# A change to a kernel

A Trainium2 kernel in raw Bass. Each change is traced through the code before it is run; then its result is given, and at the end why.

## The inputs

From the reference program:

~~~python
kernel_name = 'mk_xattn_ffn_d2_seqx_r8_37a8e2'
~~~

The reference program's inputs, by name, type and shape:

~~~text
x: float32 [16, 56, 256]
ctx_1024: float32 [16, 1500, 128]
L0_xattn_Wq: float32 [256, 256]
L0_xattn_bq: float32 [256]
L0_xattn_Wk: float32 [128, 256]
L0_xattn_bk: float32 [256]
L0_xattn_Wv: float32 [128, 256]
L0_xattn_bv: float32 [256]
L0_xattn_Wkv_dca: float32 [128, 512]
L0_xattn_bkv_dca: float32 [512]
L0_xattn_qn_w: float32 [16]
L0_xattn_qn_b: float32 [16]
L0_xattn_kn_w: float32 [16]
L0_xattn_kn_b: float32 [16]
L0_xattn_kn_dca_w: float32 [16]
L0_xattn_kn_dca_b: float32 [16]
L0_xattn_Wo: float32 [256, 256]
L0_xattn_bo: float32 [256]
L0_ffn_input_ids: int32 [4, 128]
L0_ffn_gate_w: float32 [16, 256]
L0_ffn_gate_b: float32 [16]
L0_ffn_W1: float32 [16, 176, 256]
L0_ffn_W3: float32 [16, 176, 256]
L0_ffn_W2: float32 [16, 256, 176]
L0_ffn_Ws1: float32 [176, 256]
L0_ffn_Ws3: float32 [176, 256]
L0_ffn_Ws2: float32 [256, 176]
L1_xattn_Wq: float32 [256, 2048]
L1_xattn_Wk: float32 [128, 2048]
L1_xattn_Wv: float32 [128, 2048]
L1_xattn_Wo: float32 [2048, 256]
L1_xattn_gq: float32 [128]
L1_xattn_gk: float32 [128]
L1_ffn_w_gate: float32 [832, 256]
L1_ffn_w_up: float32 [832, 256]
L1_ffn_w_down: float32 [256, 832]
~~~

## The kernel

This version passes the check below. Parts that the changes do not touch are left out, as marked.

~~~python
from contextlib import ExitStack
import numpy as np
import concourse.bass as bass
from concourse import mybir
F32 = mybir.dt.float32
BF16 = mybir.dt.bfloat16
F32R = mybir.dt.float32r
U32 = mybir.dt.uint32
ALU = mybir.AluOpType
ACT = mybir.ActivationFunctionType
X = mybir.AxisListType.X
P = 128
B, NQ, D = 16, 56, 256
C, H = 128, 16
HQ = H * NQ
HALF = HQ // 2
# ... lines 17 to 20 left out
T = B * NQ
# ... lines 22 to 24 left out
FT = 7
# ... lines 26 to 30 left out
RING = 4
# ... lines 32 to 36 left out
def first_splits(nc, g, ctx):
    sb = lambda n, s, d=F32: ctx.enter_context(nc.sbuf_tensor(f"n_{n}", s, d))
    N = lambda n: g.sem(f"n_{n}")
# ... lines 40 to 81 left out
def phase_keys(nc, g):
    with ExitStack() as ctx:
        sb = lambda n, s, d=F32: ctx.enter_context(nc.sbuf_tensor(f"n_{n}", s, d))
        N = lambda n: g.sem(f"n_{n}")
# ... lines 86 to 191 left out
        def _(pe):
            pe.wait_ge(w_split, 2)
            def step(b, i, pair):
                if held(b):
                    pe.wait_ge(y_split, b + 1)
                def squared_heads(j, s):
                    n, unit = rows1(j), 2 * (NK * b + j) + s
# ... lines 199 to 201 left out
                    for c in range(0, 1024, 512):
                        cols = slice(1024 * s + c, 1024 * s + c + 512)
# ... lines 204 to 231 left out
        def _(act):
# ... lines 233 to 235 left out
            def step(b, i, pair):
                for j in range(NK):
                    def squares(s):
                        n, unit = rows1(j), 2 * (NK * b + j) + s
# ... lines 240 to 275 left out
        def _(dve):
# ... lines 277 to 286 left out
            def step(b, i, pair):
                for j in range(NK):
                    def sums(s):
                        n, unit = rows1(j), 2 * (NK * b + j) + s
# ... lines 291 to 319 left out
def phase_layernorm(nc, g, name):
    with ExitStack() as ctx:
        sb = lambda n, s, d=F32: ctx.enter_context(nc.sbuf_tensor(f"{name}_{n}", s, d))
        st, mv, rs = sb("st", [TT, NT, 6]), sb("mv", [TT, NT, 2]), sb("rs", [TT, NT])
        ps = [ctx.enter_context(nc.psum_tensor(f"{name}_ps{i}", [P, 512], F32)) for i in range(4)]
        stats, xn_ready = g.sem(f"{name}_stats"), g.sem(f"{name}_xn_ready")
        std = [g.sem(f"{name}_std{half}") for half in range(2)]
        tr, copied = g.sem(f"{name}_tr"), g.sem(f"{name}_copied")
# ... lines 328 to 331 left out
        def _(dve):
# ... lines 333 to 340 left out
            for half in range(2):
# ... lines 342 to 344 left out
                for t in range(HT * half, HT * half + HT):
                    dve.tensor_scalar(g.xn[:, t, :], g.x[:, t, :], mv[:, t, 0:1], rs[:, t:t + 1],
                                      ALU.subtract, ALU.mult).then_inc(xn_ready, 1)
            for n in range(0, 4, 2):
                dve.wait_ge(tr, n + 1)
                dve.tensor_copy(g.xnT[:, 0, n // 2 * HALF:(n // 2 + 1) * HALF], ps[n][:, 0:HALF]).then_inc(copied, 1)
        @block.scalar
        def _(act):
# ... lines 353 to 355 left out
            for n in range(1, 4, 2):
                act.wait_ge(tr, n + 1)
                act.activation(g.xnT[:, 1, n // 2 * HALF:(n // 2 + 1) * HALF], ps[n][:, 0:HALF], ACT.Copy).then_inc(copied, 1)
# ... lines 359 to 367 left out
def phase_queries0(nc, g):
    with ExitStack() as ctx:
        sb = lambda n, s, d=F32: ctx.enter_context(nc.sbuf_tensor(f"q0_{n}", s, d))
        S = lambda n: g.sem(f"q0_{n}")
# ... lines 372 to 380 left out
        eps_set, qw_ready, d_psum, high, split, stored = [
# ... lines 382 to 386 left out
        def _(sp):
            sp.dma_start(wqa[:, :, :], g.a["L0_Wq"]).then_inc(in_done, 16)
            sp.dma_start(g.cols[:, :, :], g.a["cols0"]).then_inc(in_done, 16)
            sp.dma_start(dif[:, :], g.a["dif"]).then_inc(in_done, 16)
            load_splits(sp, g)
            for half in range(2):
                sp.wait_ge(split, half + 1)
                for n in range(2 * half, 2 * half + 2):
                    sp.dma_start(g.qcdram[:, :, n, :].rearrange("b p q -> p b q"),
                                 q4[:, n, :].bitcast(F32).rearrange("p (b q) -> p b q", b=B)).then_inc(stored, 16)
            sp.wait_ge(stored, 64)
# ... lines 398 to 423 left out
        def _(act):
            for half in range(2):
                act.wait_ge(c_psum, half + 1)
                act.activation(v2(sq[half]), ps[2 + half][:, :, 0:HALF], ACT.Square).then_inc(sq_ready, 1)
# ... lines 428 to 433 left out
            for half in range(2):
                act.wait_ge(d_psum, half + 1)
                act.activation(v2n(half, 0), ps[2 + half][:, :, 0:HALF], ACT.Copy).then_inc(high, 1)
        @block.vector
        def _(dve):
# ... lines 439 to 444 left out
            for half in range(2):
                dve.wait_ge(sq_ready, half + 1)
                dve.tensor_copy(v2(qc[half]), ps[2 + half][:, :, 0:HALF]).then_inc(c_ready, 1)
# ... lines 448 to 465 left out
def phase_dca(nc, g):
    NKD = B * DCA
    GB = 4
    with ExitStack() as ctx:
        sb = lambda n, s, d=F32: ctx.enter_context(nc.sbuf_tensor(f"d_{n}", s, d))
        S = lambda n: g.sem(f"d_{n}")
# ... lines 472 to 561 left out
        def _(act):
# ... lines 563 to 570 left out
            for n in range(G):
# ... lines 572 to 576 left out
                act.activation(f(pT[n % 2]), pt[:, 0:2 * GB * NQ], ACT.Copy).then_inc(pT_ready, 1)
                act.wait_ge(o_psum, n + 1)
                act.activation(g.od[:, :, n * GB * NQ:(n + 1) * GB * NQ],
                               po[n % 2][:, 0:2 * GB * NQ].rearrange("p (a n) -> p a n", a=2), ACT.Copy).then_inc(o_ready, 1)
# ... lines 581 to 587 left out
        def _(dve):
# ... lines 589 to 612 left out
            for half in range(2):
                dve.tensor_scalar(kT[:, half, :], pt[:, half * NKD:(half + 1) * NKD], g.cols[:, half, 4:5], HD0 ** -0.5,
# ... lines 615 to 623 left out
            def shift(n):
# ... lines 625 to 630 left out
                dve.tensor_tensor(p3(n), s3, along(smax[n % 2][:, :]), ALU.subtract).then_inc(s_ready, 1)
# ... lines 632 to 645 left out
def query_weights(nc, g, ctx):
    sb = lambda n, s, d=F32: ctx.enter_context(nc.sbuf_tensor(f"q1_{n}", s, d))
    g.wq = [sb(f"wq{i}", [P, 2, HC * HD1]) for i in range(2)]
    g.wqh, g.wql = [[sb(f"{n}{i}", [P, 2, HC * HD1], F32R) for i in range(2)] for n in ("wqh", "wql")]
    g.wq_in = [g.sem(f"q1_wq_in{i}") for i in range(2)]
    g.wq_high, g.wq_split = g.sem("q1_wq_high"), g.sem("q1_wq_split")
def load_wq(sp, g, c):
    sp.dma_start(g.wq[c % 2][:, :, :], g.a["L1_Wq"][c]).then_inc(g.wq_in[c % 2], 16)
def split_wq(pool, g, c):
    w, high, low = g.wq[c % 2][:, :, :], g.wqh[c % 2][:, :, :], g.wql[c % 2][:, :, :]
    pool.wait_ge(g.wq_in[c % 2], 16 * (c // 2) + 16)
    pool.tensor_tensor(high, w, g.ones[:, 0:1].unsqueeze(1).broadcast_to([P, 2, HC * HD1]), ALU.mult).then_inc(g.wq_high, 1)
    pool.wait_ge(g.wq_high, c + 1)
    pool.tensor_tensor(low, w, high, ALU.subtract).then_inc(g.wq_split, 1)
# ... lines 660 to 665 stand in the diff
        scale, eps = sb("scale", [P, 3]), sb("eps", [P, 1])
        xh, xl = sb("xh", [P, 2, T], F32R), sb("xl", [P, 2, T], F32R)
        wk = [sb(f"wk{i}", [P, HC, C]) for i in range(2)]
# ... lines 669 to 676 stand in the diff
        po = [ctx.enter_context(nc.psum_tensor(f"q1_po{i}", [P, 512], F32)) for i in range(2)]
        sc_in, wk_in, sc_ready = S("sc_in"), [S("wk_in0"), S("wk_in1")], S("sc_ready")
        x_high, x_split = S("x_high"), S("x_split")
        wk_scaled, wk_high, wk_split = S("wk_scaled"), S("wk_high"), S("wk_split")
# ... lines 681 to 687 stand in the diff
        def piece(u):
            v = u - BACK
            return (v, v // NT, v % NT // 2, v % 2) if v >= 0 else None
# ... lines 691 to 693 left out
        def _(sp):
# ... lines 695 to 702 left out
                load_wq(sp, g, c)
                sp.wait_ge(wk_split, c - 1)
                load_wk(sp, c)
# ... lines 706 to 716 stand in the diff
                if c >= 2:
                    pool.wait_ge(q_psum, NT * (c - 1))
                split_wq(pool, g, c)
            def key_weights_of(c):
                pool.wait_ge(wk_scaled, c + 1)
                if c >= 2:
                    pool.wait_ge(out_psum, NT * (c - 1))
                pool.tensor_tensor(wkh[c % 2][:, :, :], wk[c % 2][:, :, :], g.ones[:, 0:1].unsqueeze(1).broadcast_to([P, HC, C]),
                                   ALU.mult).then_inc(wk_high, 1)
                pool.wait_ge(wk_high, c + 1)
# ... lines 727 to 737 stand in the diff
            query_weights_of(2)
            low_outputs(0)
            query_weights_of(3)
            low_outputs(1)
            key_weights_of(2)
            low_outputs(2)
            low_outputs(3)
            key_weights_of(3)
            for n in range(4, NG):
                low_outputs(n)
        @block.tensor
        def _(pe):
            def project(u):
# ... lines 751 to 757 left out
                cols = slice(t * TT, (t + 1) * TT)
                for k in range(2):
                    high, low = xh[:, k, cols], xl[:, k, cols]
# ... lines 761 to 772 left out
            def back(v, c, h, half):
# ... lines 774 to 776 left out
                if v >= 2:
                    pe.wait_ge(copied, 2 * v - 2)
                high, low = v2(qh[c % 2], half)[:, h, :], v2(ql[c % 2], half)[:, h, :]
                dst = po[v % 2][:, 0:HALF]
                pe.matmul(dst, wkh[c % 2][:, h, :], high, start=True, stop=False)
                pe.matmul(dst, wkh[c % 2][:, h, :], low, start=False, stop=False)
                pe.matmul(dst, wkl[c % 2][:, h, :], high, start=False, stop=True).then_inc(out_psum, 1)
            for u in range(UNITS + BACK):
# ... lines 785 to 788 left out
                if piece(u):
                    back(*piece(u))
        @block.scalar
        def _(act):
            for half in range(2):
                act.activation(v2(xh, half), v2(g.xnT, half), ACT.Copy).then_inc(x_high, 1)
# ... lines 795 to 804 left out
            def high(u):
                c, t = u // NT, u % NT
                act.wait_ge(qT_psum, u + 1)
                if t == 0 and c >= 2:
                    act.wait_ge(out_psum, NT * (c - 1))
                act.activation(qh[c % 2][:, :, t * TT:(t + 1) * TT],
                               tp[u % 2][:, 0:HC * TT].rearrange("p (h n) -> p h n", h=HC), ACT.Copy).then_inc(q_high, 1)
# ... lines 812 to 825 stand in the diff
                if 0 <= u - 1 < UNITS:
                    root(u - 1)
                if u < UNITS:
                    square(u)
                if piece(u):
                    out(*piece(u))
        @block.vector
        def _(dve):
            for half in range(2):
                dve.wait_ge(x_high, half + 1)
                dve.tensor_tensor(v2(xl, half), v2(g.xnT, half), v2(xh, half), ALU.subtract).then_inc(x_split, 1)
# ... lines 837 to 850 left out
            def low(u):
                c, t = u // NT, u % NT
                dve.wait_ge(q_high, u + 1)
                cols = slice(t * TT, (t + 1) * TT)
                dve.tensor_tensor(ql[c % 2][:, :, cols], tp[u % 2][:, 0:HC * TT].rearrange("p (h n) -> p h n", h=HC),
                                  qh[c % 2][:, :, cols], ALU.subtract).then_inc(q_low, 1)
# ... lines 857 to 861 left out
                    dve.wait_ge(sc_ready, 2)
                dve.wait_ge(wk_in[c % 2], 16 * (c // 2) + 16)
                dve.tensor_scalar(wk[c % 2][:, :, :], wk[c % 2][:, :, :], scale[:, 2:3], None, ALU.mult).then_inc(wk_scaled, 1)
# ... lines 865 to 871 stand in the diff
                if 0 <= u - HL < UNITS:
                    low(u - HL)
                if u < UNITS:
                    sums(u)
                if u < UNITS and u % NT == 3:
# ... lines 877 to 882 stand in the diff
    g.y1 = [sb(f"y1{i}", [P, NK, C + 1]) for i in range(2)]
    g.Qh, g.Ql = [sb(f"{n}0", [P, HQ], F32R) for n in ("Qh", "Ql")]
    g.ys_in, g.y1_in = [[g.sem(f"a1_{n}_in{i}") for i in range(2)] for n in ("ys", "y1")]
    g.q_stored = [g.sem(f"q1_stored{i}") for i in range(2)]
def output_weights(nc, g, ctx):
    sb = lambda n, s: ctx.enter_context(nc.sbuf_tensor(f"p1_{n}", s, F32))
    g.S0, g.M = sb("S0", [P, NK, HQ]), sb("M", [P, H, D])
    for m, n in ((g.yh, "yh"), (g.yl, "yl")):
        m.append(ctx.enter_context(nc.sbuf_tensor(f"a1_{n}1", [P, SEQ], F32R)))
# ... lines 892 to 897 stand in the diff
    sp.dma_start(g.y1[i][0:KR1, NK - 1, 0:C],
                 g.a["ctx"][b, (NK - 1) * P:SEQ, :]).then_inc(g.y1_in[i], 16)
# ... lines 900 to 906 left out
def phase_attention1(nc, g):
    rows = lambda j: P if j < NK - 1 else KR1
# ... lines 909 to 920 stand in the diff
        sb = lambda n, s, d=F32: ctx.enter_context(nc.sbuf_tensor(f"a1_{n}", s, d))
        two = lambda n, s, d=F32: [sb(f"{n}{i}", s, d) for i in range(2)]
        yh, yl, y1, ys_in, y1_in = g.yh, g.yl, g.y1, g.ys_in, g.y1_in
        mb2, Qh, Ql = sb("mb2", [P, HQ]), [g.Qh, sb("Qh1", [P, HQ], F32R)], [g.Ql, sb("Ql1", [P, HQ], F32R)]
        S = [g.S0, sb("S1", [P, NK, HQ])]
        mx, mb = two("mx", [P, HQ]), sb("mb", [P, HQ])
        mcol, diag, ones = sb("mcol", [P, FT]), sb("diag", [P, HQ], F32R), sb("ones", [P, P], F32R)
        rden, on, oT = sb("rden", [P, FT]), sb("on", [P, FT, C]), sb("oT", [P, HQ])
        ring = [ctx.enter_context(nc.psum_tensor(f"a1_ring{i}", [P, 512], F32)) for i in range(RING)]
        tb = ctx.enter_context(nc.psum_tensor(f"a1_tb", [P, 512], F32))
        ob = [ctx.enter_context(nc.psum_tensor(f"a1_ob{i}", [P, 512], F32)) for i in range(3)]
        N = lambda n: g.sem(f"a1_{n}")
        one_set = N("one_set")
        s_ready, s_scaled, mx_ready = N("s_ready"), N("s_scaled"), N("mx_ready")
        mT_ready, mT_taken, diag_ready = N("mT_ready"), N("mT_taken"), N("diag_ready")
# ... lines 936 to 942 stand in the diff
        from_ = lambda b, least: not isinstance(b, int) or b >= least
        by_act = lambda unit: sum(2 * j + 1 <= unit for j in ACT_HALF)
# ... lines 945 to 953 left out
        def _(sp):
            def load_next(b, i):
                if from_(b, 2):
                    sp.wait_ge(s_ready, SC * (b - 1))
                load_split(sp, g, b, i)
                sp.dma_start(Qh[i][:, :].bitcast(F32), g.qhdram[b]).then_inc(ys_in[i], 16)
                sp.dma_start(Ql[i][:, :].bitcast(F32), g.qldram[b]).then_inc(ys_in[i], 16)
# ... lines 961 to 963 left out
            for i in range(2):
                sp.wait_ge(g.q_stored[i], 16 * NG)
# ... lines 966 to 974 left out
            refill(B - 2, 0)
            refill(B - 1, 1)
# ... lines 977 to 983 stand in the diff
                def scores(j):
                    n = rows(j)
                    if j == 0:
# ... lines 987 to 1002 stand in the diff
                                pe.wait_ge(s_scaled, SC * b + unit + 1 - (by_act(unit) if first else 0))
                        cols = slice(half * HALF, (half + 1) * HALF)
                        dst = ring[r][0:n, 0:HALF]
                        high, low = yh[i][:, j * P:j * P + n], yl[i][:, j * P:j * P + n]
                        pe.matmul(dst, high, Qh[i][:, cols], start=True, stop=False)
                        pe.matmul(dst, high, Ql[i][:, cols], start=False, stop=False)
                        mm = pe.matmul(dst, low, Qh[i][:, cols], start=False, stop=True)
                        mm.then_inc(s_ready, 1)
                def output(bb, j, k_):
                    n = rows(j)
                    pe.wait_ge(p_ready, NK * bb + j + 1)
                    for k, (lo, hi) in enumerate(OI):
                        for q in range(lo, hi):
                            mm = pe.matmul(ob[k][:, (q - lo) * (C + 1):(q - lo + 1) * (C + 1)],
                                           S[k_][0:n, j, q * P:(q + 1) * P], y1[k_][0:n, j, :],
# ... lines 1018 to 1020 left out
                def maxima(k):
                    if k:
                        pe.wait_ge(mT_taken, 2 * (b - 1) + 1)
                    else:
                        pe.wait_ge(mx_ready, NK * b)
                        if from_(b, 3):
                            pe.wait_ge(oT_copied, 2 * (b - 2))
# ... lines 1028 to 1031 left out
                def spread():
                    if isinstance(b, int) and b == 1:
                        pe.wait_ge(one_set, 3)
# ... lines 1035 to 1042 stand in the diff
                    pe.wait_ge(on_ready, 3 * (b - 1))
                    if k:
                        pe.wait_ge(oT_copied, 2 * (b - 2) + 1)
                    else:
                        pe.wait_ge(mT_taken, 2 * b if back else 2 * B)
                    for q in range(lo, hi):
                        mm = pe.transpose(tb[:, (q - lo) * P:(q - lo + 1) * P], on[:, q, :], g.ident[:, :])
                    mm.then_inc(oT_ready, 1)
                def weights(lo, hi):
                    for m in range(lo, hi):
                        if m == 0:
                            pe.wait_ge(g.wo_in, 16)
                            pe.wait_ge(g.wv_in, 16)
                        if m >= 3:
                            pe.wait_ge(m_copied, m - 2)
                        for k in range(2):
                            mm = pe.matmul(ob[m % 3][:, k * D:(k + 1) * D], g.wv[:, 2 * m + k, :], g.M[:, 2 * m + k, :],
                                           start=True, stop=True)
                        mm.then_inc(m_psum, 1)
                for j in range(NK):
                    if front:
                        scores(j)
                    if isinstance(b, int) and b == 1 and j in WEIGHTS:
                        weights(*WEIGHTS[j])
                    if back and j == 1:
                        maxima(0)
                    if end and j < LAG:
                        for t in ((NK - LAG - 1 + j,) if j < LAG - 1 else (NK - 2, NK - 1)):
# ... lines 1071 to 1077 stand in the diff
                            pe.wait_ge(y1_in[1 - i], 32 * (pair + i))
                            if isinstance(b, int) and b == 1:
                                pe.wait_ge(m_copied, NM)
# ... lines 1081 to 1094 left out
        def _(dve):
            for i in range(2):
                dve.memset(y1[i][:, :, C:C + 1], 1.0).then_inc(one_set, 1)
            def shift(b, k, j, by):
                n = rows(j)
                dve.tensor_tensor(S[k][0:n, j, :], S[k][0:n, j, :], by[0:n, :], ALU.subtract).then_inc(dve_shifted, 1)
# ... lines 1101 to 1116 left out
            def step(b, pair, i, front, nxt, back, end):
# ... lines 1118 to 1120 left out
                for j in range(NK):
                    n = rows(j)
                    if last and j == 2:
                        shift(B - 2, i, DVE_END[1], mb)
                        dve.wait_ge(mb_ready, 2 * B)
# ... lines 1126 to 1128 left out
                    if end and j == LAG:
                        dve.wait_ge(p_used, NK * (b - 1))
                        if from_(b, 3):
                            dve.wait_ge(oT_ready, 2 * (b - 2))
                        normalise(b)
                    if front:
# ... lines 1135 to 1141 stand in the diff
                                S[i][0:n, j, half * HALF:(half + 1) * HALF].rearrange("p (h q) -> p h q", h=8),
                                ring[r][0:n, 0:HALF].rearrange("p (h q) -> p h q", h=8),
                                rk.unsqueeze(2).broadcast_to([n, 8, NQ]), ALU.mult).then_inc(s_scaled, 1)
                    if back and j == 1:
                        reduced(b, 0)
                    if front and j == 1:
                        if first:
                            for k in range(2):
                                dve.wait_ge(g.q_stored[k], 16 * NG)
                            dve.tensor_copy(ones[:, :], g.ones[:, :]).then_inc(one_set, 1)
                        dve.wait_ge(s_scaled, SC * b + 4)
                        dve.tensor_tensor(mx[i][:, :], S[i][:, 0, :], S[i][:, 1, :], ALU.max).then_inc(mx_ready, 2)
                    if back and j == 1:
                        reduced(b, 1)
                    if front and j >= 2:
                        dve.wait_ge(s_scaled, SC * b + 2 * j + 2 - (by_act(2 * j + 1) if first else 0))
# ... lines 1158 to 1160 left out
                        dve.tensor_tensor(mx[i][0:n, :], mx[i][0:n, :], S[i][0:n, j, :], ALU.max).then_inc(mx_ready, 1)
                if first:
                    dve.sem_inc(s_scaled, len(ACT_HALF))
# ... lines 1164 to 1171 left out
        def _(pool):
            def step(b, pair, i, front, nxt, back, end):
                last = isinstance(b, int) and b == B
                for j in range(NK):
                    n = rows(j)
                    if back and not (last and j in DVE_LAST) and not (isinstance(b, int) and b == B - 1 and j in DVE_END):
                        if j == 0 or last and j == 1:
                            pool.wait_ge(mb_ready, 2 * b)
                        pool.tensor_tensor(S[1 - i][0:n, j, :], S[1 - i][0:n, j, :], (mb2 if last else mb)[0:n, :], ALU.subtract)\
# ... lines 1181 to 1188 left out
        @block.scalar
        def _(act):
            def step(b, pair, i, front, nxt, back, end):
# ... lines 1192 to 1198 stand in the diff
                                       ACT.Copy, scale=g.rk[0:n, b, j, 8 + h:9 + h]).then_inc(act_scaled, 1)
                def weights(lo, hi):
                    for m in range(lo, hi):
                        act.wait_ge(m_psum, m + 1)
                        act.activation(g.M[:, 2 * m:2 * m + 2, :].rearrange("p a n -> p (a n)"), ob[m % 3][:, :], ACT.Copy)\
                           .then_inc(m_copied, 1)
                joined = isinstance(b, int) and b == 1
                if isinstance(b, int) and b == 0:
                    for j in ACT_HALF:
# ... lines 1208 to 1213 stand in the diff
                        for q in range(lo, hi):
                            act.activation(diag[:, q * P:(q + 1) * P], g.ident[:, :], ACT.Copy, scale=mcol[:, q:q + 1])\
                               .then_inc(diag_ready, 1)
# ... lines 1217 to 1230 stand in the diff
                        elif last and j in DVE_LAST:
                            act.wait_ge(dve_shifted, len(DVE_END) + DVE_LAST.index(j) + 1)
                        else:
                            act.wait_ge(shifted, NK * (b - 1) + by_pool(j) - (len(DVE_END) if last else 0))
                        act.activation(S[1 - i][0:n, j, :], S[1 - i][0:n, j, :], ACT.Exp).then_inc(p_ready, 1)
                    if end and j in (LAG - 2, LAG - 1):
                        k = j - LAG + 2
                        lo, hi = TI[k]
                        if k == 0 and from_(b, 3):
                            act.wait_ge(stored, 16 * (b - 2))
                        act.wait_ge(oT_ready, 2 * (b - 2) + k + 1)
                        act.activation(oT[:, lo * P:hi * P], tb[:, 0:(hi - lo) * P], ACT.Copy).then_inc(oT_copied, 1)
                        if k:
                            act.wait_ge(oT_copied, 2 * (b - 1))
                            act.dma_start(od[b - 2], oT[:, :]).then_inc(stored, 16)
# ... lines 1246 to 1252 left out
def first_keys(nc, g, ctx):
    sb = lambda n, s: ctx.enter_context(nc.sbuf_tensor(f"a0_{n}", s, F32))
# ... lines 1255 to 1260 left out
    g.c0_in, g.w_in, g.b_in = [g.sem(f"a0_{n}") for n in ("c_in", "w_in", "b_in")]
    g.kT_in, g.v_in, g.qc_in = g.sem("a0_kT_in"), *[[g.sem(f"a0_{n}_in{i}") for i in range(2)] for n in ("v", "qc")]
# ... lines 1263 to 1277 left out
def phase_attention0(nc, g):
    rows = lambda j: P if j < NK - 1 else KR0
# ... lines 1280 to 1284 left out
    with ExitStack() as ctx:
        sb = lambda n, s, d=F32: ctx.enter_context(nc.sbuf_tensor(f"a0_{n}", s, d))
        two = lambda n, s, d=F32: [sb(f"{n}{i}", s, d) for i in range(2)]
        N = lambda n: g.sem(f"a0_{n}")
        kT, qc, v1, octx, kT_in, v_in, qc_in = g.kT, g.qc, g.v1, g.octx, g.kT_in, g.v_in, g.qc_in
        kh, kl = two("kh", [P, 2, SEQ0], F32R), two("kl", [P, 2, SEQ0], F32R)
        QH, QL, QM = [two(n, [P, 2, HALF], F32R) for n in ("QH", "QL", "QM")]
        pr = sb("pr", [P, 4, 2, HALF])
# ... lines 1293 to 1425 left out
        def _(act):
            def high(b, i, chunk):
# ... lines 1428 to 1431 left out
                act.activation(kh[i][:, :, lo:hi], kT[:, :, lo:hi], ACT.Copy).then_inc(k_high, 1)
            def step(p, i, pair):
                for s in range(NK):
                    if held(p):
                        n, t = rows(s), NK * p + s
                        for unit in range(2):
                            act.wait_ge(s_ready, 2 * t + unit + 1)
                            if unit == 0 and later(t - 3):
                                act.wait_ge(p_used, t - 3)
                            act.activation(pr[0:n, s % 4, unit, :], sc[(2 * s + unit) % 3][0:n, 0:HALF], ACT.Exp).then_inc(p_ready, 1)
# ... lines 1442 to 1445 left out
        def _(pool):
            def low(b, i, chunk):
                lo, hi = CHUNKS[chunk]
                pool.wait_ge(k_high, 3 * b + chunk + 1)
                pool.tensor_tensor(kl[i][:, :, lo:hi], kT[:, :, lo:hi], kh[i][:, :, lo:hi], ALU.subtract).then_inc(k_low, 1)
# ... lines 1451 to 1488 left out
        def _(dve):
# ... lines 1490 to 1497 left out
            def step(p, i, pair):
                for s in range(0, NK, 2):
# ... lines 1500 to 1519 left out
                    if s == NK - 2 and held(p + 1):
# ... lines 1521 to 1523 left out
                        for half in range(2):
                            dve.wait_ge(mrow, 2 * b + half + 1)
                            dve.tensor_tensor(QM[1 - i][:, half, :], pre[0][:, half, 0:HALF], QH[1 - i][:, half, :], ALU.add)\
# ... lines 1527 to 1531 left out
def phase_project0(nc, g):
    with ExitStack() as ctx:
        sb = lambda n, s, d=F32: ctx.enter_context(nc.sbuf_tensor(f"p0_{n}", s, d))
        N = lambda n: g.sem(f"p0_{n}")
# ... lines 1536 to 1569 left out
def phase_project1(nc, g):
    with ExitStack() as ctx:
        sb = lambda n, s, d=F32: ctx.enter_context(nc.sbuf_tensor(f"p1_{n}", s, d))
        N = lambda n: g.sem(f"p1_{n}")
# ... lines 1574 to 1576 left out
        ps = [ctx.enter_context(nc.psum_tensor(f"p1_ps{i}", [P, 512], F32)) for i in range(8)]
        ot_in = [g.ot0_in, N("ot_in1")]
        acc_ready, sum_ready, back, added = [N(n) for n in ("acc_ready", "sum_ready", "back", "added")]
# ... lines 1580 to 1585 stand in the diff
        def _(pe):
            for half in range(2):
                pe.wait_ge(ot_in[half], 16)
                for h in range(H):
                    for dk in range(2):
                        mm = pe.matmul(ps[4 + 2 * half + dk][:, 0:HALF].rearrange("p (b q) -> p b q", b=NB),
# ... lines 1592 to 1594 left out
                if half == 0:
                    pe.wait_ge(g.wabs_sums, 3)
                    pe.matmul(ps[0][:, 0:3], g.ones[:, :], g.wabs[:, :], start=True, stop=True).then_inc(g.wsum_psum, 1)
            pe.wait_ge(g.w_steps, 1)
            for m in range(NT // 2):
# ... lines 1600 to 1605 left out
                mm.then_inc(back, 1)
# ... lines 1607 to 1610 left out
        def _(dve):
            sum_ternary(dve, g)
            for half in range(2):
                dve.wait_ge(acc_ready, half + 1)
                for dk in range(2):
                    dve.tensor_copy(sumT[:, dk, half * HALF:(half + 1) * HALF], ps[4 + 2 * half + dk][:, 0:HALF])\
# ... lines 1617 to 1619 left out
            for m in range(NT // 2):
                dve.wait_ge(back, m + 1)
                xs = g.x[:, 2 * m:2 * m + 2, :]
                dve.tensor_tensor(xs, xs, ps[m][0:TT, :].rearrange("p (a n) -> p a n", a=2), ALU.add).then_inc(added, 1)
def phase_moe(nc, g):
    SLOTS = E * CAP
    NOE = 99.0
    with ExitStack() as ctx:
        sb = lambda n, s, d=F32: ctx.enter_context(nc.sbuf_tensor(f"m_{n}", s, d))
        N = lambda n: g.sem(f"m_{n}")
# ... lines 1630 to 1636 left out
        rows = sb("rows", [TT, 2, NT, D + 1])
# ... lines 1638 to 1645 left out
        th = [spare[n][:, T + HALF:T + HALF + FF] for n in range(2)]
        hs, ts = [spare[n][:, 0:T] for n in range(2)], [spare[n][:, T:T + HALF] for n in range(2)]
        yg = rows[:, :, :, 0:D]
# ... lines 1649 to 1655 left out
        side = N("side_steps")
# ... lines 1657 to 1673 left out
        def _(sp):
            def load_w(lo, hi, sem):
                sp.dma_start(w13[:, lo:hi, :, :, :], g.a["W13"][:, lo:hi]).then_inc(sem, 16)
                sp.dma_start(w2a[:, lo:hi, :], g.a["W2a"][:, lo:hi]).then_inc(sem, 16)
                sp.dma_start(w2b[:, lo:hi, :], g.a["W2b"][:, lo:hi]).then_inc(sem, 16)
# ... lines 1679 to 1699 left out
        def _(pool):
            pool.wait_ge(c_in, 16 * 6)
            pool.tensor_copy(rows[:, :, :, D], pair_id[:, :, :]).then_inc(rows_ready, 1)
            pool.tensor_tensor(rows[:, 1, :, 0:D], g.xn[:, :, :], g.ones[0:TT, 0:1].unsqueeze(1).broadcast_to([TT, NT, D]),
# ... lines 1704 to 1707 left out
            for t in range(NT):
                for k in range(2):
                    pool.indirect_dma_start(
                        out=xbuf, out_offset=bass.IndirectOffsetOnAxis(ap=su[:, k * NT + t:k * NT + t + 1], axis=0),
                        in_=rows[:, k, t, :], in_offset=None).then_inc(scattered, 16)
# ... lines 1713 to 1804 left out
        def _(act):
            act.activation(rows[:, 0, :, 0:D], g.xn[:, :, :], ACT.Copy).then_inc(rows_ready, 1)
# ... lines 1807 to 1820 left out
            def step(n, pair, i):
# ... lines 1822 to 1827 left out
                if at_stage(n, 2):
# ... lines 1829 to 1832 left out
                    act.activation(heT[i][:, 0, :], bH[i][:, 0:P], ACT.Copy).then_inc(hT_ready, 1)
                    act.activation(heT[i][0:FB, 1, :], bH[i][0:FB, P:2 * P], ACT.Copy).then_inc(hT_ready, 1)
                if at_stage(n, 3):
# ... lines 1836 to 1839 left out
                    act.activation(ye[1 - i][:, :], bY[1 - i][:, 0:D], ACT.Copy, scale=0.5).then_inc(y_ready, 1)
# ... lines 1841 to 1848 left out
        def _(dve):
# ... lines 1850 to 1867 left out
            dve.reciprocal(a3(sk), a3(dd)).then_inc(side, 1)
            dve.tensor_scalar(a3(tmp), a3(up), 1.0, None, ALU.is_equal).then_inc(side, 1)
            dve.wait_ge(act_steps, 2)
            dve.wait_ge(side, 2)
# ... lines 1872 to 1878 left out
            for k in range(2):
# ... lines 1880 to 1883 left out
                if k == 0:
                    step(dve.tensor_tensor(a3(oh[0]), be(eid[:, :]), bt(ei[:, 0, :]), ALU.is_equal))
                    dve.scalar_tensor_tensor(out=a3(sk), in0=a3(oh[0]), scalar=-3e38, in1=a3(sk), op0=ALU.mult,
                                             op1=ALU.add).then_inc(side, 1)
                    dve.wait_ge(side, 3)
                else:
                    dve.tensor_tensor(a3(oh[1]), be(eid[:, :]), bt(ei[:, 1, :]), ALU.is_equal).then_inc(side, 1)
                    dve.wait_ge(side, 4)
                    step(dve.tensor_tensor(a3(A), a3(oh[0]), a3(oh[1]), ALU.add))
            for k in range(2):
                dve.tensor_tensor(a3(tmp if k else up), a3(oh[k]), a3(sc), ALU.mult).then_inc(side, 1)
                dve.wait_ge(side, 5 + 2 * k)
                dve.tensor_reduce(w[:, k, :], a3(tmp if k else up), X, ALU.add).then_inc(side, 1)
            dve.wait_ge(side, 8)
# ... lines 1898 to 1901 left out
            for k in range(2):
                dve.tensor_tensor(a3(tmp if k else up), a3(oh[k]), a3(pos), ALU.mult).then_inc(side, 1)
                dve.wait_ge(side, 9 + 2 * k)
                dve.tensor_reduce(ps_[:, k, :], a3(tmp if k else up), X, ALU.add).then_inc(side, 1)
            dve.wait_ge(side, 12)
# ... lines 1907 to 1909 left out
            dve.tensor_tensor(a3(sidx), a3(sidx), a3(trash), ALU.subtract).then_inc(side, 1)
            dve.wait_ge(side, 13)
# ... lines 1912 to 1914 left out
            dve.tensor_tensor(a3(w), a3(w), a3(valid), ALU.mult).then_inc(side, 1)
            dve.wait_ge(side, 14)
            dve.tensor_tensor(a3(w), a3(w), den[:, :].unsqueeze(1).broadcast_to([TT, 2, NT]), ALU.mult).then_inc(side, 1)
# ... lines 1918 to 1965 left out
    sb = lambda n, s, d=F32: ctx.enter_context(nc.sbuf_tensor(f"b_{n}", s, d))
# ... lines 1967 to 1996 left out
def phase_bitlinear(nc, g):
    with ExitStack() as ctx:
        sb = lambda n, s, d=F32: ctx.enter_context(nc.sbuf_tensor(f"b_{n}", s, d))
        N = lambda n: g.sem(f"b_{n}")
# ... lines 2001 to 2013 left out
        gu_psum, tanh_ready, h_steps, hT_psum, hT_ready, d_psum, added, stored = [
# ... lines 2015 to 2174 left out
def build(nc, a, out):
    with ExitStack() as ctx:
        sb = lambda n, s, d=F32: ctx.enter_context(nc.sbuf_tensor(n, s, d))
        g = Shared()
        g.a, g.out = a, out
        g.sem = nc.alloc_semaphore
        g.x = sb("x", [TT, NT, D])
        g.rk = sb("rk", [P, B, NK, H])
        g.ident, g.ones = sb("ident", [P, P]), sb("ones", [P, P])
# ... lines 2184 to 2187 left out
        g.qhdram, g.qldram, g.odram = [nc.dram_tensor(f"{n}dram", [B, P, HQ], F32).ap() for n in ("qh", "ql", "o")]
# ... lines 2189 to 2204 left out
                    nc.sbuf_tensor("cols", [P, 2, 5], F32) as g.cols:
# ... lines 2206 to 2227 left out
def laid_out(i):
    rows = lambda w: w.reshape(2, P, -1).transpose(1, 0, 2)
# ... lines 2230 to 2237 left out
    cols = np.stack([np.stack([bq[s], rep(i["L0_xattn_qn_w"]), rep(i["L0_xattn_qn_b"]),
# ... lines 2239 to 2300 left out
~~~

## The check

Each version is built for the chip and then run in the instruction-level simulator with its race detector on. The run must end, and the outputs must be finite and agree with the reference within bounds. A version can fail by a data race, a semaphore race, a deadlock, NaN or inf, wrong values, a read of memory that it has not written, or a refusal by the build. The simulator fills memory that was never written with NaN and refuses most reads of bytes that still belong to an earlier tile.

## Change 1, to the kernel above

~~~diff
--- before.py
+++ after.py
@@ -660,6 +660,8 @@
 def phase_queries1(nc, g):
     UNITS = NC * NT
     TR, HL, BACK = 2, 3, NT + 3
+    STORED = [0, 1, 0, 1, 0, 1, 1, 0]
+    SHARED = 5
     with ExitStack() as ctx:
         sb = lambda n, s, d=F32: ctx.enter_context(nc.sbuf_tensor(f"q1_{n}", s, d))
         S = lambda n: g.sem(f"q1_{n}")
@@ -669,8 +671,11 @@
         wkh, wkl = [[sb(f"{n}{i}", [P, HC, C], F32R) for i in range(2)] for n in ("wkh", "wkl")]
         qh, ql = [[sb(f"{n}{i}", [P, HC, T], F32R) for i in range(2)] for n in ("qh", "ql")]
         sq, ss = [sb(f"sq{i}", [TT, HC * HD1]) for i in range(2)], sb("ss", [TT, 4, HC])
-        qo = [sb(f"qo{i}", [P, B, 2 * NQ]) for i in range(2)]
-        qe = [sb(f"qe{i}", [P, B, 2 * NQ], F32R) for i in range(2)]
+        by_batch = lambda t: t.rearrange("p k n -> p (k n)").rearrange("p (b q) -> p b q", b=B)
+        qo = [sb(f"qo{i}", [P, B, 2 * NQ])[:, :, :] for i in range(2)] + [by_batch(g.xnT[:, :, :])]
+        qe = [sb(f"qe{i}", [P, B, 2 * NQ], F32R)[:, :, :] for i in range(2)] + [by_batch(xh[:, :, :])]
+        place = [0, 1, 0, 1, 0, 1, 2, 0]
+        batches = lambda half: slice(B // 2 * half, B // 2 * (half + 1))
         qn = [g.xn[:, 2 * k:2 * k + 2, :].rearrange("p a n -> p (a n)") for k in range(4)]
         pq = [ctx.enter_context(nc.psum_tensor(f"q1_pq{i}", [P, 512], F32)) for i in range(4)]
         tp = [ctx.enter_context(nc.psum_tensor(f"q1_tp{i}", [P, 512], F32)) for i in range(2)]
@@ -681,7 +686,8 @@
         q_psum, squared, summed, rooted, inverted, q_normed = [
             S(n) for n in ("q_psum", "squared", "summed", "rooted", "inverted", "q_normed")]
         qT_psum, q_high, q_low = S("qT_psum"), S("q_high"), S("q_low")
-        out_psum, copied, q0_high, q0_split, lowered = S("out_psum"), S("copied"), S("q0_high"), S("q0_split"), S("lowered")
+        out_psum, copied, q0_high, q0_split = S("out_psum"), S("copied"), S("q0_high"), S("q0_split")
+        lowered = [S("lowered0"), S("lowered1")]
         block = ctx.enter_context(nc.Block())
         v2 = lambda t, half: t[:, :, half * HALF:(half + 1) * HALF]
         by_head = lambda t: t.rearrange("p (h d) -> p h d", h=HC)
@@ -706,11 +712,12 @@
             for n in range(NG):
                 cols = slice(2 * NQ * n, 2 * NQ * (n + 1))
                 sp.wait_ge(copied, 8 * n + 8)
-                sp.dma_start(g.qhdram[:, :, cols].rearrange("b c n -> c b n"), qe[n % 2][:, :, :].bitcast(F32))\
-                    .then_inc(g.q_stored[n % 2], 16)
-                sp.wait_ge(lowered, 2 * n + 2)
-                sp.dma_start(g.qldram[:, :, cols].rearrange("b c n -> c b n"), qo[n % 2][:, :, :])\
-                    .then_inc(g.q_stored[n % 2], 16)
+                sp.dma_start(g.qhdram[:, :, cols].rearrange("b c n -> c b n"), qe[place[n]].bitcast(F32))\
+                    .then_inc(g.q_stored[STORED[n]], 16)
+                sp.wait_ge(lowered[0], n + 1)
+                sp.wait_ge(lowered[1], n + 1)
+                sp.dma_start(g.qldram[:, :, cols].rearrange("b c n -> c b n"), qo[place[n]])\
+                    .then_inc(g.q_stored[STORED[n]], 16)
         @block.gpsimd
         def _(pool):
             def query_weights_of(c):
@@ -727,11 +734,10 @@
                 pool.tensor_tensor(wkl[c % 2][:, :, :], wk[c % 2][:, :, :], wkh[c % 2][:, :, :], ALU.subtract).then_inc(wk_split, 1)
             def low_outputs(n):
                 pool.wait_ge(q0_split, n + 1)
-                for half in range(2):
-                    batches = slice(B // 2 * half, B // 2 * (half + 1))
+                for half in range(1 if n >= SHARED else 2):
                     pool.wait_ge(copied, 8 * n + 6 + 2 * half)
-                    pool.tensor_tensor(qo[n % 2][:, batches, :].bitcast(F32R), qo[n % 2][:, batches, :], qe[n % 2][:, batches, :],
-                                       ALU.subtract).then_inc(lowered, 1)
+                    pool.tensor_tensor(qo[place[n]][:, batches(half), :].bitcast(F32R), qo[place[n]][:, batches(half), :],
+                                       qe[place[n]][:, batches(half), :], ALU.subtract).then_inc(lowered[half], 1)
             key_weights_of(0)
             query_weights_of(1)
             key_weights_of(1)
@@ -812,14 +818,14 @@
             def out(v, c, h, half):
                 n, side = v // 4, h % 2
                 act.wait_ge(out_psum, v + 1)
-                if v % 4 == 0 and n >= 2:
-                    act.wait_ge(g.q_stored[n % 2], 32 * (n // 2))
+                if v % 4 == 0 and n >= 2 and place[n] < 2:
+                    act.wait_ge(g.q_stored[place[n]], 32 * place[:n].count(place[n]))
                 for t in (qo, qe):
-                    act.activation(t[n % 2][:, 8 * half:8 * half + 8, side * NQ:(side + 1) * NQ],
+                    act.activation(t[place[n]][:, 8 * half:8 * half + 8, side * NQ:(side + 1) * NQ],
                                    po[v % 2][:, 0:HALF].rearrange("p (b q) -> p b q", q=NQ), ACT.Copy).then_inc(copied, 1)
                 if v % 4 == 2:
                     act.wait_ge(copied, 2 * v + 1)
-                    act.activation(g.Qh[:, 2 * NQ * n:2 * NQ * (n + 1)], qo[n % 2][:, 0, :], ACT.Copy).then_inc(q0_high, 1)
+                    act.activation(g.Qh[:, 2 * NQ * n:2 * NQ * (n + 1)], qo[place[n]][:, 0, :], ACT.Copy).then_inc(q0_high, 1)
             for u in range(UNITS + BACK):
                 if 0 <= u - HL < UNITS:
                     high(u - HL)
@@ -865,7 +871,11 @@
             def first_low(n):
                 dve.wait_ge(q0_high, n + 1)
                 cols = slice(2 * NQ * n, 2 * NQ * (n + 1))
-                dve.tensor_tensor(g.Ql[:, cols], qo[n % 2][:, 0, :], g.Qh[:, cols], ALU.subtract).then_inc(q0_split, 1)
+                dve.tensor_tensor(g.Ql[:, cols], qo[place[n]][:, 0, :], g.Qh[:, cols], ALU.subtract).then_inc(q0_split, 1)
+            def low_outputs(n):
+                dve.wait_ge(copied, 8 * n + 8)
+                dve.tensor_tensor(qo[place[n]][:, batches(1), :].bitcast(F32R), qo[place[n]][:, batches(1), :],
+                                  qe[place[n]][:, batches(1), :], ALU.subtract).then_inc(lowered[1], 1)
             for u in range(UNITS + BACK):
                 if 0 <= u - 1 < UNITS:
                     normalise(u - 1)
@@ -877,6 +887,8 @@
                     scale_keys(u // NT)
                 if piece(u) and piece(u)[0] % 4 == 2:
                     first_low(piece(u)[0] // 4)
+                if piece(u) and piece(u)[0] % 4 == 3 and piece(u)[0] // 4 >= SHARED:
+                    low_outputs(piece(u)[0] // 4)
 def first_context(nc, g, ctx):
     sb = lambda n, s, d=F32: ctx.enter_context(nc.sbuf_tensor(f"a1_{n}", s, d))
     g.yh, g.yl = [[sb(f"{n}0", [P, SEQ], F32R)] for n in ("yh", "yl")]
@@ -892,6 +904,7 @@
     g.wv = sb("wv", [P, H, C])
     g.ot0 = g.S0[:, 0:B // 2, :]
     g.wo_in, g.wv_in, g.ot0_in = g.sem("p1_wo_in"), g.sem("p1_wv_in"), g.sem("p1_ot0_in")
+    g.o_stored = g.sem("p1_o_stored")
 def load_rows(sp, g, b, i):
     sp.dma_start(g.y1[i][:, 0:NK - 1, 0:C],
                  g.a["ctx"][b, 0:(NK - 1) * P, :].rearrange("(j p) c -> p j c", p=P)).then_inc(g.y1_in[i], 16)
@@ -909,12 +922,15 @@
     LAG = 5
     SC = 2 * NK
     USES = SC + 2
+    SPREAD = 3
+    SLOT = 2 * SPREAD + 2
+    slot_of = lambda unit: unit + (2 if unit >= SLOT else 0)
     OI = [(0, 3), (3, 6), (6, 7)]
     TI = [(0, 4), (4, 7)]
     DVE_END = (10, 11)
     DVE_LAST = (0, 2, 3, 5, 7, 8, 10)
     NM = H // 2
-    WEIGHTS = {0: (0, 2), 3: (2, 4), 4: (4, 6), 5: (6, NM)}
+    WEIGHTS = {0: (0, 2), 2: (2, 4), 4: (4, 6), 5: (6, NM)}
     ACT_HALF = range(2, NK, 2)
     od = g.odram
     with ExitStack() as ctx:
@@ -936,7 +952,7 @@
         mb_psum, mb_ready, shifted = N("mb_psum"), N("mb_ready"), N("shifted")
         p_ready, p_used = N("p_ready"), N("p_used")
         rden_ready, on_ready = N("rden_ready"), N("on_ready")
-        oT_ready, oT_copied, stored = N("oT_ready"), N("oT_copied"), N("stored")
+        oT_ready, oT_copied, stored = N("oT_ready"), N("oT_copied"), g.o_stored
         dve_shifted = N("dve_shifted")
         m_psum, m_copied, act_scaled = N("m_psum"), N("m_copied"), N("act_scaled")
         block = ctx.enter_context(nc.Block())
@@ -977,7 +993,6 @@
             sp.wait_ge(p_used, NK * (B - 1))
             sp.wait_ge(stored, 16 * (B // 2))
             sp.dma_start(g.ot0, od[0:B // 2].rearrange("b c n -> c b n")).then_inc(g.ot0_in, 16)
-            sp.wait_ge(stored, 16 * B)
         @block.tensor
         def _(pe):
             def step(b, pair, i, front, nxt, back, end):
@@ -987,16 +1002,16 @@
                         pe.wait_ge(ys_in[i], 64 * pair + (64 if i else 32))
                     first = isinstance(b, int) and b == 0
                     for half in range(2):
-                        use = 2 * j + half + (2 if j >= 3 else 0)
+                        use = slot_of(2 * j + half)
                         r = (USES * i + use) % RING
                         if use < 4:
                             if from_(b, 1):
                                 pe.wait_ge(s_scaled, SC * b - 3 + use)
-                        elif use in (10, 11):
+                        elif use in (SLOT + 4, SLOT + 5):
                             if from_(b, 1):
-                                pe.wait_ge(mb_ready, 2 * (b - 1) + use - 9)
+                                pe.wait_ge(mb_ready, 2 * (b - 1) + use - SLOT - 3)
                         else:
-                            unit = use - 4 if use < 10 else use - 6
+                            unit = use - 4 if use < SLOT + 4 else use - 6
                             if first and unit % 2 and unit // 2 in ACT_HALF:
                                 pe.wait_ge(act_scaled, 8 * (ACT_HALF.index(unit // 2) + 1))
                             else:
@@ -1035,8 +1050,8 @@
                     for half in range(2):
                         pe.wait_ge(diag_ready, FT * b - (0 if half else FT - TI[0][1]))
                         if front:
-                            pe.wait_ge(s_scaled, SC * b + half + 3)
-                        pe.matmul(ring[(USES * i + 6 + half) % RING][:, 0:HALF], ones[:, :],
+                            pe.wait_ge(s_scaled, SC * b + SLOT - 4 + half + 1)
+                        pe.matmul(ring[(USES * i + SLOT + half) % RING][:, 0:HALF], ones[:, :],
                                   diag[:, half * HALF:(half + 1) * HALF], start=True, stop=True).then_inc(mb_psum, 1)
                 def transposes_out(k):
                     lo, hi = TI[k]
@@ -1071,7 +1086,7 @@
                             output(b - 2, t, i)
                     if back and j == 1:
                         maxima(1)
-                    if back and j == 2:
+                    if back and j == SPREAD:
                         spread()
                     if back and j > LAG:
                         if j == LAG + 1:
@@ -1135,7 +1150,7 @@
                         if from_(b, 2):
                             dve.wait_ge(p_used, NK * (b - 2) + j + 1)
                         for half in range(1 if first and j in ACT_HALF else 2):
-                            r = (USES * i + 2 * j + half + (2 if j >= 3 else 0)) % RING
+                            r = (USES * i + slot_of(2 * j + half)) % RING
                             dve.wait_ge(s_ready, SC * b + 2 * j + half + 1)
                             rk = g.rk[0:n, b, j, 8 * half:8 * half + 8]
                             dve.tensor_tensor(
@@ -1192,7 +1207,7 @@
                 ended, last = (isinstance(b, int) and b == v for v in (B - 1, B))
                 by_pool = lambda j: j + 1 - sum(k <= j for k in (DVE_LAST if last else DVE_END if ended else ()))
                 def scaled(j):
-                    n, r = rows(j), (2 * j + 1 + (2 if j >= 3 else 0)) % RING
+                    n, r = rows(j), slot_of(2 * j + 1) % RING
                     act.wait_ge(s_ready, 2 * j + 2)
                     for h in range(8):
                         act.activation(S[i][0:n, j, HALF + h * NQ:HALF + (h + 1) * NQ], ring[r][0:n, h * NQ:(h + 1) * NQ],
@@ -1208,6 +1223,7 @@
                         scaled(j)
                 if joined:
                     weights(*WEIGHTS[0])
+                    weights(*WEIGHTS[2])
                 if back:
                     for k, (lo, hi) in enumerate(TI):
                         act.wait_ge(mT_taken, 2 * (b - 1) + k + 1)
@@ -1217,14 +1233,14 @@
                     if from_(b, 2) and not last:
                         act.wait_ge(shifted, NK * (b - 1))
                     for half in range(2):
-                        r = (USES * i + 6 + half) % RING
+                        r = (USES * i + SLOT + half) % RING
                         act.wait_ge(mb_psum, 2 * (b - 1) + half + 1)
                         act.activation((mb2 if last else mb)[:, half * HALF:(half + 1) * HALF], ring[r][:, 0:HALF], ACT.Copy)\
                            .then_inc(mb_ready, 1)
                 for j in range(NK):
                     n = rows(j)
-                    if joined and j + 3 in WEIGHTS:
-                        weights(*WEIGHTS[j + 3])
+                    if joined and j in (0, 1):
+                        weights(*WEIGHTS[j + 4])
                     if back:
                         if ended and j in DVE_END:
                             act.wait_ge(dve_shifted, DVE_END.index(j) + 1)
@@ -1580,6 +1596,7 @@
         block = ctx.enter_context(nc.Block())
         @block.sync
         def _(sp):
+            sp.wait_ge(g.o_stored, 16 * B)
             sp.dma_start(ot[1][:, :, :], g.odram[NB:B].rearrange("b c n -> c b n")).then_inc(ot_in[1], 16)
             load_ternary(sp, g)
         @block.tensor
~~~

### Trace

1. Inventory, in the diff's order.
 - phase_queries1 adds `STORED`, `SHARED = 5` and `place`. Slot 2 of `qo` is a view of `g.xnT`, and slot 2 of `qe` a view of `xh`.
 - `lowered` becomes two semaphores, one per half.
 - SP indexes by `place[n]`, increments `g.q_stored[STORED[n]]`, and waits on both `lowered`.
 - Pool's `low_outputs` keeps both halves for n < 5 and only half 0 from n = 5.
 - ACT's `out` uses `place`, with a new slot wait.
 - DVE gains `low_outputs`, called for n >= 5.
 - `g.o_stored` replaces the local `stored`; its last wait moves to phase_project1's SP.
 - phase_attention1 moves the spread from j = 2 to j = 3 (`SLOT = 8`), with `slot_of`, new ring waits and a `WEIGHTS` key 3 changed to 2. ACT takes weights 2 and 3 before the diagonals.

2. Shapes. `qn` has four pairs of tiles, so NT = 8 and TT = 112. A slot is 16 × 112 = 1792 floats per partition, and `g.xnT` and `xh` are 2 × 896 = 1792. The views keep the partition in dim 0. `xh` is F32R like `qe`, and ACT writes both. The operands are legal.

3. Does group 6 overwrite `xh` or `g.xnT` while they are still needed? Group 6 is v = 24..27, and BACK = 11, so u = 35..38. `out(24)` waits `out_psum` 25. On PE, `back(24)` follows the last project, u = 31, and the Trainium skill states that matmuls start and complete in program order. The DVE reads of `g.xnT` and `xh` feed `xl`, which those projections consume. This overwrite is ordered.

4. Slot waits on ACT: n = 2 waits q_stored[0] 32; n = 3, [1] 32; n = 4, [0] 64; n = 5, [1] 64; n = 6 none; n = 7, place 0 with count 3, [0] 96. STORED sends groups 0, 2, 4, 7 to [0] and 1, 3, 5, 6 to [1]. Group 7's stores follow its own `copied`, hence the 96 wait, so [0] at 96 is exactly groups 0, 2, 4. Totals are 4 × 32 = 128 each. If NG is 8, as the eight-entry lists imply, that equals `16 * NG`.

5. Is DVE's half-1 subtraction ordered with its inputs? It waits `copied` 8n+8, the count after `out` at v % 4 == 3 (2 per v). It touches batches 8..15, while `first_low` and the Qh copy read batch 0. The data access itself is sound.

6. Who increments `lowered[1]`? Groups 0 to 4: Pool, in `low_outputs`, second trip. Groups 5 to 7: DVE. SP waits `lowered[1] >= n + 1`. For n = 4 the value is 5 and the intended increment is Pool's fifth. Can DVE's group-5 increment arrive before it?
 - DVE's group 5 waits `copied` 48, all of ACT's outputs through v = 23.
 - ACT at v = 20 waits q_stored[1] 64, so groups 1 and 3 are stored. SP issued group 3 after `lowered[1] >= 4`, which puts Pool's first four increments before it.
 - Group 4 is in slot 0 and group 5 in slot 1, so nothing in ACT's wait names group 4.
 - PE's `back` for v = 16..23 uses chunk 2 keys, which Pool splits before `low_outputs(2)`. Chunk 3 keys, split just before `low_outputs(4)`, serve only v >= 24.
 - Pool's group 4 waits on ACT and DVE; the printed lines make neither of them wait for Pool's group 4 before DVE's group 5.

7. Hence a permitted schedule: Pool has done group 4's half 0, so `lowered[0]` is 5, and its half 1 is late. ACT finishes group 5, and DVE raises `lowered[1]` from 4 to 5. SP passes both waits and stores `qo[0]` while Pool is still subtracting batches 8..15. Does group 6 limit it? It uses slot 2 without a slot wait, so DVE may add a sixth increment as well. Only group 7's wait for 96 closes the loop, and that needs group 4 stored. The wait for 5 can therefore be met by either of two unordered increments on different engines. The omitted lines of the DVE loop could add an edge only through `normalise`, `sums` or key scaling; none of the printed Pool outputs they would need is group 4's.

8. Final storage of slot 2: SP leaves the block without a DMA wait, so `xh` can be read after its context closes. In attention1 DVE writes S0 rows 0 and 1 before its q_stored wait at j = 1. Whether S0 starts over `xh` depends on the allocation order in build, left out. This stays undecided.

9. Ring. Units 0..7 take uses 0..7, the spread 8 and 9, later units +2. Use 10 displaces unit 6 (10-4); use 12 displaces the spread and waits mb_ready 2(b-1)+1; use 14 displaces use 10, unit 8 (14-6). The spread displaces units 4 and 5 and waits s_scaled SC*b+5 and +6. All agree.

10. At b = 0 there is no spread, so use 13 (unit 11) overwrites bank 1 holding unit 5, whose reader is ACT's `scaled(2)`. Is that waited for? Unit 9 at use 11 waits s_scaled 8 - by_act(7) = 7, reached when DVE scales unit 7, after row 2's maximum. That maximum reads ACT's half of row 2, so an act_scaled wait must stand before it; lines 1158 to 1160 are left out. With it, the order holds. Unit 4 is DVE's own and earlier.

11. Weights at b = 1: PE issues m = 0, 1 at j = 0 and m = 2, 3 at j = 2, before the spread at j = 3. ACT takes 0 to 3 before the diagonals the spread needs. Scores for j = 2 and 3 need DVE's units 0 to 3 of this step, which do not depend on ACT's diagonals. No cycle appears.

12. `o_stored`: project1's SP waits 16*B before loading `odram[NB:B]`, so the DRAM read is covered. `oT` was allocated last in attention1, beyond `S1`, while `sumT` is small; the addresses cannot be formed from printed lines.

13. Weighing: counts, shapes and the ring hold. The standing fault is `lowered[1]`, shared by Pool and DVE across the switch at n = 5 with an intermediate wait at 5. The simulated timing may well run Pool first, but nothing printed imposes it. The forecast is a semaphore race at SP's wait for group 4, with a data race on `qo[0]` as its consequence.

Verdict before the run: it fails with a semaphore race (chance of passing: 24 in 100).

### Result

The version failed with a semaphore race.

~~~text
SemaphoreRace: DVE (I-15071) increments semaphore 180:q1_lowered1 from 5 to 6 and is not ordered after SP (I-13746)'s wait for it >= 5, which can be met by Pool (I-13820) (incremented it to 5) and also by this update: on hardware the wait may pass after either.
~~~

## Trying a fix

Steps 6 and 7 found it: SP's wait for `q1_lowered1` >= 5 (group 4) can be met by Pool's fifth increment or by DVE's first, group 5's, reported as 5 to 6. A repair needs one incrementing engine per semaphore; splitting by engine needs no third one.

~~~diff
--- before.py
+++ after.py
@@ -715,6 +715,7 @@
                 sp.dma_start(g.qhdram[:, :, cols].rearrange("b c n -> c b n"), qe[place[n]].bitcast(F32))\
                     .then_inc(g.q_stored[STORED[n]], 16)
-                sp.wait_ge(lowered[0], n + 1)
-                sp.wait_ge(lowered[1], n + 1)
+                sp.wait_ge(lowered[0], n + 1 + min(n + 1, SHARED))
+                if n >= SHARED:
+                    sp.wait_ge(lowered[1], n + 1 - SHARED)
                 sp.dma_start(g.qldram[:, :, cols].rearrange("b c n -> c b n"), qo[place[n]])\
                     .then_inc(g.q_stored[STORED[n]], 16)
@@ -738,5 +739,5 @@
                     pool.wait_ge(copied, 8 * n + 6 + 2 * half)
                     pool.tensor_tensor(qo[place[n]][:, batches(half), :].bitcast(F32R), qo[place[n]][:, batches(half), :],
-                                       qe[place[n]][:, batches(half), :], ALU.subtract).then_inc(lowered[half], 1)
+                                       qe[place[n]][:, batches(half), :], ALU.subtract).then_inc(lowered[0], 1)
             key_weights_of(0)
             query_weights_of(1)
~~~

Pool alone now raises `lowered[0]`: SP waits 2n + 2 up to 10 at n = 4, then 11, 12, 13. DVE alone raises `lowered[1]`, waited as 1, 2, 3. Each engine's later increments follow its counted ones. No semaphore is added and no new cycle appears. The remaining risk is a fault hidden so far: group 6's stores from `xh` and `g.xnT`, or the last `oT` store, may overlap later tensors whose addresses rest on left-out lines. Chance of passing: 72 in 100.

The patched version passed the check.

The run confirms that the race is gone and that no hidden fault shows in the simulator; the patched version was not run on a chip. It cures the fault and keeps the split, the slots and the overlap. "A repair needs one incrementing engine per semaphore" is too strong: an edge that orders DVE's increment after Pool's counted one would also do. The forecast's doubts about addresses rested on left-out lines. No other printed place shows the slip.

## Why change 1 failed

The rule comes from the message and from how a wait for at least a count works: where, as here, every increment adds 1, an increment that the wait does not count must be ordered after the wait, or after the increments that it counts. Before the change Pool alone raised `lowered`, so its program order gave that.

By the code, a chip could be harmed: SP would send `qo[0]` to `g.qldram` while Pool still subtracts batches 8 to 15, storing unlowered values. The Trainium skill's overview states that the engines run in parallel and meet only through semaphores. Not run.

The trace in hindsight. The forecast was right. Steps 4, 6 and 7 decided it, and they hold on a recount: `copied` 48, the slot wait 64 on `g.q_stored[1]`, group 4 in slot 0, and the missing edge from Pool's group 4 to DVE's group 5.

Step 10's count holds as well: unit 9 has use 11, which displaces unit 7, and `by_act(7)` counts j = 2 alone, so the wait at b = 0 is 8 - 1 = 7.

Steps 8, 10 and 12 rested in part on left-out lines. The patched version keeps those places unchanged, and its pass settles their doubts for the simulator only.

To carry over. When part of a job moves to a second engine that raises the same counting semaphore, check at the switch whether the new engine's first increment can arrive before the old engine's last, and so meet an intermediate wait.
